# A change to a kernel

A Trainium2 kernel in raw Bass. Each change is traced through the code before it is run; then its result is given, and at the end why.

## The inputs

From the reference program:

~~~python
kernel_name = 'mk_conv_seq_d1_conv_nchw1024_r2_447b41'
_drawn_inputs = setup_inputs
def setup_inputs(seed: int=0):
    np.random.seed(seed)
    _w = jnp.asarray
    def _rec_inputs():
        import jax
        import jax.numpy as jnp
        _gk = jax.random.key(seed)
        x = -4.65e-05 + 0.9999 * jax.random.normal(jax.random.fold_in(_gk, 1), (8, 512, 32, 48), jnp.float32)
        return x
    x = _rec_inputs()
    def _L0_conv_setup():
        import jax, jax.numpy as jnp
        import numpy as np
        EPS = 1e-12
        key = jax.random.key(seed)
        k1, k2, k3, k4 = jax.random.split(key, 4)
        B, C, H, W_sp = (8, 512, 32, 48)
        N = 40
        x = jax.random.normal(k1, (B, C, H, W_sp), dtype=jnp.float32)
        centroids = jax.random.normal(k2, (N, C), dtype=jnp.float32)
        W = jax.random.normal(k3, (C, C), dtype=jnp.float32) * 0.02
        b = jax.random.normal(k4, (C,), dtype=jnp.float32) * 0.02
        return {'x': x, 'centroids': centroids, 'W': W, 'b': b}
    _L0_conv_all = _L0_conv_setup()
    _L0_conv_in = {k: v for k, v in _L0_conv_all.items() if k in ('centroids', 'W', 'b')}
    del _L0_conv_all
    return {'x': x, 'L0_conv_centroids': _L0_conv_in['centroids'], 'L0_conv_W': _L0_conv_in['W'], 'L0_conv_b': _L0_conv_in['b']}
def setup_inputs(seed=0):
    import zlib
    import numpy as np
    out = dict(_drawn_inputs(seed))
    spreads = {}
    factors = {}
    for name, (base, spread) in spreads.items():
        noise = np.random.default_rng([zlib.crc32(name.encode()), seed]).standard_normal(out[name].shape)
        drawn = base * np.exp(spread * noise) if base else spread * noise
        out[name] = jnp.asarray(drawn.astype(out[name].dtype))
    for name, factor in factors.items():
        out[name] = (out[name] * factor).astype(out[name].dtype)
    return out
~~~

## The kernel

This version passes the check below. Parts that the changes do not touch are left out, as marked.

~~~python
from contextlib import ExitStack
import numpy as np
import concourse.bass as bass
from concourse import mybir
F32 = mybir.dt.float32
F32R = mybir.dt.float32r
BF16 = mybir.dt.bfloat16
ALU = mybir.AluOpType
ACT = mybir.ActivationFunctionType
AXIS_X = mybir.AxisListType.X
P = 128
BATCH, C, HW, N = 8, 512, 32 * 48, 40
KC = C // P
UNIT = 512
PARTS = HW // UNIT
UNITS = BATCH * PARTS
TILES = UNIT // P
Q = 4
QT = UNIT // Q
BLK = 32
NPAD = 64
HALF = TILES // 2
COPIES = 3
USED = COPIES * N
NK = P
LAG = 2
LOW = P // 2
EPS = 1e-12
TAIL = UNITS - 1 - PARTS
SPLIT = 2
DIRECT = 3
TURNED = (PARTS + 1, PARTS + 2)
TURNS = ((PARTS + 1, (0,)), (PARTS + 1, (1,)), (PARTS + 1, (2, 3)), (PARTS + 2, (0, 1)), (PARTS + 2, (2, 3)))
KEPT = 5
def wait(eng, sem, value):
    if value > 0:
        eng.wait_ge(sem, value)
def y_on_vector(g, h):
    return g == 0 or (g == 1 or g >= TAIL) and h == 1
def low_on_vector(g, h):
    return (g == 1 or g >= TAIL) and h == 1
def made(on_vector, g, h):
    by_vector = sum(on_vector(*divmod(i, 2)) for i in range(2 * g + h + 1))
    return by_vector, 2 * g + h + 1 - by_vector
def split(g):
    return g > 2 * PARTS and g % PARTS < SPLIT
def splits(g):
    return sum(split(i) for i in range(g + 1))
def sum_order(b):
    return (0, 1, 2) if b == 0 else (1, 2, 0) if b == 1 else (2, 0, 1)
def by_vector(g):
    return sum(i not in TURNED for i in range(PARTS, g + 1))
def blocks_loaded(g):
    return sum(i not in TURNED and (g - i) % 2 == 0 for i in range(PARTS, g + 1))
def folded(g):
    return max(0, g + 1 - DIRECT)
def build(nc, x, cent, w, bias, out):
    ctx = ExitStack()
    with ctx:
        def sb(name, shape, dt):
            return ctx.enter_context(nc.sbuf_tensor(name, shape, dt))
        def ps(name, shape):
            return ctx.enter_context(nc.psum_tensor(name, shape, F32))
        def sem(name):
            return ctx.enter_context(nc.semaphore(name))
        X = [sb(f"x{j}", [P, KC, HW], F32) for j in range(2)]
        XS = [sb(f"xs{j}", [P, C // BLK, QT], F32) for j in range(2)]
        XT = sb("xt", [P, PARTS, TILES, C], F32)
        XR = sb("xr", [P, SPLIT, TILES, C], F32)
        Z = [sb(f"z{j}", [P, KC, UNIT], F32) for j in range(2)]
        SQ = sb("sq", [P, 2, UNIT], F32)
        upper_sum = sb("upper_sum", [LOW, UNIT], F32)
        SHL = sb("shl", [P, UNIT], F32R)
        YH = [sb(f"yh{j}", [P, KC, UNIT], F32R) for j in range(2)]
        YL = [sb(f"yl{j}", [P, KC, UNIT], F32R) for j in range(2)]
        WH = sb("wh", [P, KC, C], F32R)
        WL = sb("wl", [P, KC, C], F32R)
        OUT = [sb(f"o{j}", [P, KC, UNIT], F32) for j in range(2)]
        simS = sb("sims", [P, PARTS, HALF, P], F32)
        oh = sb("oh", [P, PARTS * TILES, NPAD], F32)
        oh3 = sb("oh3", [P, PARTS * TILES, NK], BF16)
        ohT = [sb(f"oht{j}", [NK, HW], BF16) for j in range(2)]
        sumsH = sb("sums_h", [P, C], F32R)
        sumsL = sb("sums_l", [P, C], F32R)
        part = sb("part", [NK, C], BF16)
        G = sb("g", [NK, C], BF16)
        cols = sb("cols", [P, 6], F32)
        count, count1, rcount = (cols[0:NK, j:j + 1] for j in range(3))
        below2, below3 = cols[0:NK, 3:4], cols[0:NK, 4:5]
        warm = cols[:, 5:6]
        best = sb("best", [P, PARTS * TILES], F32)
        rank = sb("rank", [P, PARTS * TILES, N], BF16)
        cT = sb("c_t", [P, KC, NPAD], F32)
        bcol = sb("bcol", [P, KC], F32)
        ident = sb("ident", [P, P], F32)
# ... lines 96 to 103 left out
        craw, csq = SQ[:, 0, :], SQ[:, 1, :]
        column_tiles = (slice(0, N), slice(NPAD, NPAD + N))
        main, gat, fa = ps("main", [P, 2, UNIT]), ps("gat", [P, 2, UNIT]), ps("fa", [P, 2, UNIT])
        al, sumP = ps("al", [P, UNIT]), ps("sump", [P, UNIT])
        simP = [fa[:, 0, 0:256], fa[:, 1, 0:256], fa[:, 0, 256:512]]
        simT = fa[:, :, :].rearrange("p a (s h n) -> p (a s h) n", h=2, n=NPAD)[:, 0:PARTS * TILES, 0:N]
        first = fa[:, 1, 384:384 + PARTS * TILES]
        ohP = fa[:, :, :].rearrange("p a n -> p (a n)").bitcast(BF16)
        second_half = gat[:, 0, 0:UNIT // 2]
        def mean(b):
            return al[0:NK, :] if b == 0 else fa[0:NK, 0, :]
        first_in = [[sem(f"first_in{u}_{k}") for k in range(KC)] for u in range(PARTS)]
        x_in = [[sem(f"x_in{j}_{u}") for u in range(PARTS)] for j in range(2)]
# ... lines 117 to 125 left out
        sims_done, simS_done, simT_done = sem("sims_done"), sem("sims_kept"), sem("simt_done")
        arg_step, oh_done, oh3_done = sem("arg_step"), sem("oh_done"), sem("oh3_done")
        ohP_done, ohT_in, ohT_done = sem("ohp_done"), sem("oht_in"), sem("oht_done")
        tr_done, c_done, cop_done = sem("tr_done"), sem("c_done"), sem("cop_done")
        sumsH_done, sumsL_done = sem("sumsh_done"), sem("sumsl_done")
        moved_done, folded_done = sem("moved_done"), sem("folded_done")
        rc_step, mean_step, rest_step, g_ready = sem("rc_step"), sem("mean_step"), sem("rest_step"), sem("g_ready")
        gat_done, z_done, sq_done = sem("gat_done"), sem("z_done"), sem("sq_done")
        pair_done, s_done, sh_done, sl_done = sem("pair_done"), sem("s_done"), sem("sh_done"), sem("sl_done")
        rest1_done, rest2_done = sem("rest1_done"), sem("rest2_done")
        upper_done, fold_done = sem("upper_done"), sem("fold_done")
        two_done, four_done = sem("two_done"), sem("four_done")
# ... lines 138 to 141 left out
        x_rows = x.rearrange("b (k p) s -> b p k s", p=P)
        x_blocks = x.rearrange("b (m j) s -> b j m s", j=BLK)
        out_rows = out.rearrange("b (k p) s -> b p k s", p=P)
        block = ctx.enter_context(nc.Block())
        def wT(k):
            return (gat[:, 0, :], gat[:, 1, :], main[:, 0, :], main[:, 1, :])[k]
        def span(g):
            return slice(g % PARTS * UNIT, (g % PARTS + 1) * UNIT)
        def pair(h):
            return slice(2 * h, 2 * h + 2)
        def banks(g, h):
            return main if g < LAG and h == 1 else gat
        def squares(g, h):
            if g < DIRECT:
                return (OUT[0][:, :, :], OUT[1][:, :, :], XR[:, 0, :, :])[g][:, pair(h), :]
            return SQ[:, :, :] if h == 0 else gat[:, :, :]
        def turn_bank(tiles):
            first_tile = tiles[0] % HALF
            return (gat, main)[tiles[0] // HALF][:, first_tile:first_tile + len(tiles), :]
        def halfword(words, which):
            return words.rearrange("p t c -> p (t c)").bitcast(BF16).rearrange("p (c w) -> p c w", w=2)[:, :, which]
        def plain(g):
            return g < PARTS or g in TURNED
        def wait_onehot(eng, b):
            if b == 0:
                eng.wait_ge(ohT_done, 1)
            else:
                eng.wait_ge(ohT_in, 16 * b)
        def wait_y(eng, g, h):
            by_vector, by_pool = made(y_on_vector, g, h)
            if y_on_vector(g, h):
                eng.wait_ge(y_dve, by_vector)
            else:
                eng.wait_ge(y_pool, by_pool)
        def wait_low(eng, g, h):
            by_vector, by_pool = made(low_on_vector, g, h)
            if low_on_vector(g, h):
                eng.wait_ge(lo_dve, by_vector)
            else:
                eng.wait_ge(lo_pool, by_pool)
        @block.sync
        def _(sp):
            def load_x(g):
                b, u = divmod(g, PARTS)
                if b >= 2:
                    for h in range(2):
                        wait_y(sp, g - 2 * PARTS, h)
                sp.dma_start(X[b % 2][:, :, span(g)], x_rows[b, :, :, span(g)]).then_inc(x_in[b % 2][u], 16)
            def load_xs(g):
                if blocks_loaded(g) > 1:
                    wait(sp, tr_done, by_vector(g - 2))
                for q in range(Q):
                    at = g % PARTS * UNIT + q * QT
                    sp.dma_start(XS[g % 2][q * BLK:(q + 1) * BLK, :, :], x_blocks[g // PARTS, :, :, at:at + QT]
                                 ).then_inc(xs_in[g % 2], 16)
            def transpose_onehot(b):
                sp.wait_ge(oh3_done, b + 1)
                wait(sp, gat_done, 2 * PARTS * (b - 1))
                sp.dma_start_transpose(ohT[b % 2][:, :].rearrange("n (s i) -> n s i", i=P),
                                       oh3[:, :, :].rearrange("p s n -> p (s n)")).then_inc(ohT_in, 16)
            def store(g):
                sp.wait_ge(relu_done, KC * (g + 1))
                sp.dma_start(out_rows[g // PARTS, :, :, span(g)], OUT[g % 2][:, :, :]).then_inc(out_done[g % 2], 16)
# ... lines 205 to 221 left out
            for g in range(PARTS, UNITS):
                store(g - 3)
                if g + 5 < UNITS:
                    load_x(g + 5)
                if g % PARTS == 1 and g // PARTS + 1 < BATCH:
                    transpose_onehot(g // PARTS + 1)
                if g + 6 < UNITS:
                    load_xs(g + 6)
            store(UNITS - 3)
            store(UNITS - 2)
            g = UNITS - 1
            for o in range(KC - 1):
                sp.wait_ge(relu_done, KC * g + o + 1)
                sp.dma_start(out[BATCH - 1, o * P:(o + 1) * P, span(g)], OUT[g % 2][:, o, :]
                             ).then_inc(out_done[g % 2], 16)
            at, rows = span(g).start, slice((KC - 1) * P, C)
            sp.wait_ge(relu_done, KC * UNITS)
            sp.dma_start(out[BATCH - 1, rows, at:at + UNIT // 2], OUT[g % 2][:, KC - 1, 0:UNIT // 2]
                         ).then_inc(out_done[g % 2], 16)
            sp.wait_ge(last_done, 1)
            sp.dma_start(out[BATCH - 1, rows, at + UNIT // 2:at + UNIT], OUT[g % 2][:, KC - 1, UNIT // 2:UNIT]
                         ).then_inc(out_done[g % 2], 16)
            sp.wait_ge(out_done[1 - g % 2], 16 * (UNITS // 2))
            sp.wait_ge(out_done[g % 2], 16 * (UNITS // 2 + KC))
        @block.gpsimd
        def _(pool):
            pool.memset(ones[:, :].bitcast(F32), 1.0).then_inc(ones_done, 1)
            pool.memset(ident[:, :], 0.0).then_inc(ident_done, 1)
            pool.memset(select0, 0.0).then_inc(ident_done, 1)
            pool.memset(below2[:, :], 0.0).then_inc(ident_done, 1)
            pool.memset(below3[:, :], 0.0).then_inc(ident_done, 1)
            pool.wait_ge(ident_done, 4)
            pool.affine_select(out=ident[:, :], in_=ident[:, :], compare_op=ALU.not_equal, fill=1.0,
                               base=0, pattern=[[-1, P]], channel_multiplier=1).then_inc(ident_done, 1)
            pool.affine_select(out=select_rows, in_=select_rows, compare_op=ALU.not_equal, fill=1.0,
                               base=0, pattern=[[0, COPIES], [-1, N]], channel_multiplier=1).then_inc(ident_done, 1)
            for m, rows in ((below2, N), (below3, 2 * N)):
                pool.affine_select(out=m[:, :], in_=m[:, :], compare_op=ALU.is_gt, fill=-1.0,
                                   base=rows, pattern=[[0, 1]], channel_multiplier=-1).then_inc(const_done, 1)
            pool.wait_ge(ident_done, 6)
            pool.affine_select(out=select_rows, in_=select_rows, compare_op=ALU.not_equal, fill=1.0,
                               base=-NPAD, pattern=[[0, COPIES], [-1, N]], channel_multiplier=1
                               ).then_inc(ident_done, 1)
            pool.tensor_copy(identb[:, :], ident[:, :]).then_inc(const_done, 1)
            pool.wait_ge(ident_done, 7)
            pool.tensor_copy(select[:, :], select0).then_inc(const_done, 1)
            def y_half(g, h):
                if y_on_vector(g, h):
                    return
                pool.wait_ge(za_done, 2 * g + h + 1)
                z = Z[g % 2][:, pair(h), :]
                pool.tensor_tensor(z, z, X[g // PARTS % 2][:, pair(h), span(g)], ALU.add).then_inc(y_pool, 1)
            def low_half(g, h):
                if low_on_vector(g, h):
                    return
                pool.wait_ge(hi_done, 2 * g + h + 1)
                wait(pool, main_done, KC * (g - 1))
                pool.tensor_tensor(YL[g % 2][:, pair(h), :], Z[g % 2][:, pair(h), :],
                                   YH[g % 2][:, pair(h), :].bitcast(F32), ALU.subtract).then_inc(lo_pool, 1)
            def first_rest(g):
                pool.wait_ge(tr_done, by_vector(g))
                xt = XT[:, g % PARTS, :, :]
                pool.tensor_tensor(XR[:, g % PARTS, :, :].rearrange("p t c -> p (t c)"),
                                   xt.rearrange("p t c -> p (t c)"), halfword(xt, 1), ALU.subtract
                                   ).then_inc(rest1_done, 1)
            def add_chunks(g):
                for h in range(2):
                    sq = squares(g, h)
                    pool.wait_ge(sq_done, 2 * g + h + 1)
                    pool.tensor_tensor(sq[:, 0, :], sq[:, 0, :], sq[:, 1, :], ALU.add).then_inc(two_done, 1)
                pool.wait_ge(two_done, 2 * g + 2)
                first_two, last_two = squares(g, 0)[:, 0, :], squares(g, 1)[:, 0, :]
                pool.tensor_tensor(first_two, first_two, last_two, ALU.add).then_inc(four_done, 1)
            add_chunks(0)
            add_chunks(1)
            for g in range(UNITS):
                y_half(g, 0)
                y_half(g, 1)
                low_half(g, 0)
                low_half(g, 1)
                if g + 5 < UNITS and split(g + 5):
                    first_rest(g + 5)
        @block.vector
        def _(dve):
            v_ = nc.vector
            def keep_transposed():
                dve.wait_ge(xp_done, 1)
                v_.tensor_copy(XT[:, 0, 0:HALF, :], gat[:, :, :]).then_inc(xe_dve, 1)
            def transpose_half(g, h):
                M = C // BLK
                blocks = slice(h * M // 2, (h + 1) * M // 2)
                if h == 0:
                    dve.wait_ge(xs_in[g % 2], 16 * Q * blocks_loaded(g))
                    dve.wait_ge(c_done, g // PARTS * PARTS)
                last = v_.transpose(XT[:, g % PARTS, :, :].rearrange("p t (m j) -> p m t j", j=BLK)[:, blocks, :, :],
                                    XS[g % 2][:, blocks, :])
                if h == 1:
                    last.then_inc(tr_done, 1)
            def second_rest(g):
                dve.wait_ge(rest1_done, splits(g))
                xr = XR[:, g % PARTS, :, :]
                v_.tensor_tensor(halfword(xr, 0), xr.rearrange("p t c -> p (t c)"), halfword(xr, 1), ALU.subtract
                                 ).then_inc(rest2_done, 1)
            def best_sims(b):
                dve.wait_ge(simT_done, b + 1)
                wait(dve, oh_done, b)
                v_.tensor_reduce(best[:, :], simT, AXIS_X, ALU.max).then_inc(arg_step, 1)
            def first_best(b):
                shape = [P, PARTS * TILES, N]
                dve.wait_ge(arg_step, 4 * b + 1)
                v_.tensor_tensor(simT, simT, best[:, :].unsqueeze(2).to_broadcast(shape), ALU.is_ge
                                 ).then_inc(arg_step, 1)
                dve.wait_ge(arg_step, 4 * b + 2)
                v_.tensor_tensor(rank[:, :, :], simT, weight[:, :].unsqueeze(1).to_broadcast(shape), ALU.mult
                                 ).then_inc(arg_step, 1)
                dve.wait_ge(arg_step, 4 * b + 3)
                v_.tensor_reduce(first, rank[:, :, :], AXIS_X, ALU.max).then_inc(arg_step, 1)
                dve.wait_ge(arg_step, 4 * b + 4)
                wait(dve, c_done, PARTS * b)
                wait(dve, oh3_done, b)
                v_.tensor_tensor(oh[:, :, 0:N], rank[:, :, :], first.unsqueeze(2).to_broadcast(shape), ALU.is_equal
                                 ).then_inc(oh_done, 1)
            def counts(b):
                dve.wait_ge(ohT_done, b + 1)
                wait(dve, g_ready, b)
                v_.tensor_scalar(count1[:, :], count[:, :], 1.0, None, ALU.max).then_inc(rc_step, 1)
                dve.wait_ge(rc_step, 2 * b + 1)
                v_.reciprocal(rcount[:, :], count1[:, :]).then_inc(rc_step, 1)
            def fold_clusters(b):
                dve.wait_ge(moved_done, b)
                own = sumP[column_tiles[0], :]
                v_.tensor_tensor(own, upper_sum[0:N, :], own, ALU.add).then_inc(folded_done, 1)
            def low_clusters(b):
                dve.wait_ge(sumsH_done, b + 1)
                if b == 0:
                    v_.tensor_tensor(sumsL[:, :], sumP[:, :], sumsH[:, :].bitcast(F32), ALU.subtract
                                     ).then_inc(sumsL_done, 1)
                else:
                    dve.wait_ge(cop_done, b)
                    v_.tensor_tensor(sumsH[column_tiles[1], :], sumP[column_tiles[0], :],
                                     sumsH[column_tiles[0], :].bitcast(F32), ALU.subtract).then_inc(sumsL_done, 1)
            def rest_of_mean(b):
                dve.wait_ge(mean_step, 2 * b + 2)
                v_.scalar_tensor_tensor(out=mean(b), in0=part[:, :], scalar=below2[:, :], in1=mean(b),
                                        op0=ALU.mult, op1=ALU.add).then_inc(rest_step, 1)
                dve.wait_ge(rest_step, 2 * b + 1)
                v_.tensor_copy(part[:, :], mean(b)).then_inc(rest_step, 1)
            def parts_of_mean(b):
                dve.wait_ge(rest_step, 2 * b + 2)
                wait(dve, gat_done, 2 * PARTS * b)
                v_.scalar_tensor_tensor(out=G[:, :], in0=part[:, :], scalar=below3[:, :], in1=mean(b),
                                        op0=ALU.mult, op1=ALU.add).then_inc(g_ready, 1)
            def delta(g, h):
                dve.wait_ge(gat_done, 2 * g + h + 1)
                if g >= 2:
                    wait_low(dve, g - 2, h)
                v_.tensor_tensor(Z[g % 2][:, pair(h), :], banks(g, h)[:, :, :],
                                 X[g // PARTS % 2][:, pair(h), span(g)], ALU.subtract).then_inc(z_done, 1)
            def add_chunks(g, h):
                sq = squares(g, h)
                dve.wait_ge(sq_done, 2 * g + h + 1)
                v_.tensor_tensor(sq[:, 0, :], sq[:, 0, :], sq[:, 1, :], ALU.add).then_inc(two_done, 1)
                if h == 1:
                    dve.wait_ge(two_done, 2 * g + 2)
                    first_two = squares(g, 0)[:, 0, :]
                    v_.tensor_tensor(first_two, first_two, sq[:, 0, :], ALU.add).then_inc(four_done, 1)
            def add_pair(g, j):
                upper = squares(g, 1)
                dve.wait_ge(sq_done, 2 * g + 2)
                place = (SQ[:, 0, :], upper[:, 1, :])[j]
                v_.tensor_tensor(place, SQ[:, j, :], upper[:, j, :], ALU.add).then_inc(pair_done, 1)
            def add_pairs(g):
                upper = squares(g, 1)
                dve.wait_ge(pair_done, 2 * folded(g))
                wait(dve, za_done, 2 * g)
                v_.tensor_tensor(al[:, :], SQ[:, 0, :], upper[:, 1, :], ALU.add).then_inc(s_done, 1)
            def fold(g):
                dve.wait_ge(upper_done, folded(g))
                v_.tensor_tensor(al[0:LOW, :], upper_sum[:, :], al[0:LOW, :], ALU.add).then_inc(fold_done, 1)
            def low_sum(g):
                dve.wait_ge(sh_done, folded(g))
                v_.tensor_tensor(SHL[LOW:P, :], al[0:LOW, :], SHL[0:LOW, :].bitcast(F32), ALU.subtract
                                 ).then_inc(sl_done, 1)
            def scale(g, h):
                dve.wait_ge(exp_done, g + 1)
                z = Z[g % 2][:, pair(h), :]
                v_.tensor_tensor(z, z, al[:, :].unsqueeze(1).to_broadcast([P, 2, UNIT]), ALU.mult
                                 ).then_inc(za_done, 1)
            def y_half(g, h):
                if not y_on_vector(g, h):
                    return
                dve.wait_ge(za_done, 2 * g + h + 1)
                z = Z[g % 2][:, pair(h), :]
                v_.tensor_tensor(z, z, X[g // PARTS % 2][:, pair(h), span(g)], ALU.add).then_inc(y_dve, 1)
            def low_half(g, h):
                if not low_on_vector(g, h):
                    return
                dve.wait_ge(hi_done, 2 * g + h + 1)
                wait(dve, main_done, KC * (g - 1))
                v_.tensor_tensor(YL[g % 2][:, pair(h), :], Z[g % 2][:, pair(h), :],
                                 YH[g % 2][:, pair(h), :].bitcast(F32), ALU.subtract).then_inc(lo_dve, 1)
            def low_weights(k):
                dve.wait_ge(wh_done, k + 1)
                v_.tensor_tensor(WL[:, k, :], wT(k), WH[:, k, :].bitcast(F32), ALU.subtract).then_inc(wl_done, 1)
            v_.memset(cT[:, :, N:NPAD], 0.0).then_inc(cT_done, 1)
            v_.memset(cstat[:, 0:1], 1.0).then_inc(norm_step, 1)
            v_.memset(oh[:, :, :], 0.0).then_inc(const_done, 1)
            v_.memset(oh3[:, :, USED:NK], 0.0).then_inc(const_done, 1)
            for n in range(N):
                last = v_.memset(weight[:, n:n + 1], float(NPAD - n))
            last.then_inc(const_done, 1)
            dve.wait_ge(norm_step, 4)
            s = lambda c: cstat[:, c:c + 1]
# ... lines 435 to 481 left out
            for g in range(PARTS, UNITS):
# ... lines 483 to 491 left out
                y_half(g - 1, 1)
                if beside and p < 2:
                    transpose_half(g + 4, p)
                if beside and p == 2:
                    fold_clusters(b + 1)
                    counts(b + 1)
                add_pair(g, 0)
                if beside and p == 2:
                    low_clusters(b + 1)
                add_pair(g, 1)
                add_pairs(g)
                if beside and p == 0:
                    transpose_half(g + 4, 1)
                fold(g)
                if beside and p == 0:
                    transpose_half(g + 5, 0)
                if beside and p == 2:
                    rest_of_mean(b + 1)
                if beside and p == 1:
                    best_sims(b + 1)
                low_sum(g)
                low_half(g - 1, 1)
                if beside and p == 1:
                    first_best(b + 1)
                if beside and p == 2:
                    parts_of_mean(b + 1)
                    if g + 4 < UNITS:
                        transpose_half(g + 4, 0)
                        transpose_half(g + 4, 1)
                if g + 3 < UNITS and split(g + 3):
                    second_rest(g + 3)
            g = UNITS - 1
            scale(g, 0)
            scale(g, 1)
            y_half(g, 1)
            low_half(g, 1)
            dve.wait_ge(main_done, KC * UNITS + 1)
            v_.tensor_scalar(OUT[g % 2][:, KC - 1, UNIT // 2:UNIT], second_half, bcol[:, KC - 1:KC], 0.0, ALU.add,
                             ALU.max).then_inc(last_done, 1)
        @block.scalar
        def _(act):
            a_ = nc.scalar
            def keep_transposed(u, half):
                act.wait_ge(xp_done, 2 * u + half + 1)
                a_.activation(XT[:, u, HALF * half:HALF * (half + 1), :], (gat, main)[half][:, :, :],
                              ACT.Copy).then_inc(xe_act, 1)
            def keep_turned(step):
                g, tiles = TURNS[step]
                act.wait_ge(xp_done, PARTS * 2 + step + 1)
                a_.activation(XT[:, g % PARTS, tiles[0]:tiles[-1] + 1, :], turn_bank(tiles), ACT.Copy
                              ).then_inc(xe_act, 1)
            def square(g, h):
                act.wait_ge(z_done, 2 * g + h + 1)
                if g < LAG:
                    act.wait_ge(wT_ps, KC)
                    act.wait_ge(const_done, 7)
                elif h == 0:
                    wait(act, s_done, folded(g - 1))
                a_.activation(squares(g, h), Z[g % 2][:, pair(h), :], ACT.Square).then_inc(sq_done, 1)
            def move_upper(g):
                act.wait_ge(s_done, folded(g))
                act.wait_ge(folded_done, min((g + 1) // PARTS, BATCH - 1))
                a_.activation(upper_sum[:, :], al[LOW:P, :], ACT.Copy).then_inc(upper_done, 1)
            def high_sum(g):
                act.wait_ge(fold_done, folded(g))
                wait(act, one_done, g)
                a_.activation(SHL[0:LOW, :], al[0:LOW, :], ACT.Copy).then_inc(sh_done, 1)
            def exp(g):
                act.wait_ge(one_done, g + 1)
                a_.activation(al[:, :], al[:, :], ACT.Exp, scale=-1.0 / C).then_inc(exp_done, 1)
            def high_half(g, h):
                wait_y(act, g, h)
                wait(act, main_done, KC * (g - 1))
                a_.activation(YH[g % 2][:, pair(h), :], Z[g % 2][:, pair(h), :], ACT.Copy).then_inc(hi_done, 1)
            def relu(g, o, cols=slice(0, UNIT)):
                if g < 0:
                    return
                act.wait_ge(main_done, KC * g + o + 1)
                if o == 0:
                    wait(act, out_done[g % 2], 16 * (g // 2))
                a_.activation(OUT[g % 2][:, o, cols], main[:, o % 2, cols], ACT.Relu, bias=bcol[:, o:o + 1]
                              ).then_inc(relu_done, 1)
            def copy_sims(g):
                b, u = divmod(g, PARTS)
                act.wait_ge(sims_done, g + 1)
                wait(act, simT_done, b)
                dst, src = simS[:, u, :, :].rearrange("p t s -> p (t s)"), simP[u]
                if not plain(g):
                    dst = simS[:, u, :, :].rearrange("p t (q i) -> p q t i", q=Q)
                    src = simP[u].rearrange("p (q t i) -> p q t i", q=Q, t=HALF)
                a_.activation(dst, src, ACT.Copy, scale=cstat[:, 6:7]).then_inc(simS_done, 1)
            def copy_onehot(b):
                act.wait_ge(oh_done, b + 1)
                if b > 0:
                    if b == 1:
                        act.wait_ge(ohP_done, 1)
                    else:
                        act.wait_ge(ohT_in, 16 * (b - 1))
                a_.activation(oh3[:, :, 0:USED].rearrange("p s (r n) -> p s r n", r=COPIES), oh[:, :, 0:N].unsqueeze(2).to_broadcast(
                    [P, PARTS * TILES, COPIES, N]), ACT.Copy).then_inc(oh3_done, 1)
            def evacuate_onehot():
                act.wait_ge(ohP_done, 1)
                a_.activation(ohT[0][:, :], ohP[0:NK, 0:HW], ACT.Copy, accum_out=count[:, :]
                              ).then_inc(ohT_done, 1)
            def count_onehot(b):
                wait_onehot(act, b)
                act.wait_ge(simT_done, b + 1)
                wait(act, g_ready, b)
                a_.activation(simS[:, :, :, :].rearrange("p u t s -> p (u t s)").bitcast(BF16)[0:NK, 0:HW],
                              ohT[b % 2][:, :], ACT.Copy, accum_out=count[:, :]).then_inc(ohT_done, 1)
            def copy_sums(b):
                if b == 0:
                    act.wait_ge(c_done, PARTS)
                    a_.activation(sumsH[:, :], sumP[:, :], ACT.Copy).then_inc(sumsH_done, 1)
                else:
                    act.wait_ge(folded_done, b)
                    act.wait_ge(cop_done, b)
                    a_.activation(sumsH[column_tiles[0], :], sumP[column_tiles[0], :], ACT.Copy
                                  ).then_inc(sumsH_done, 1)
            def move_sums(b):
                act.wait_ge(c_done, PARTS * (b + 1))
                wait(act, fold_done, folded(PARTS * b - 2))
                a_.activation(upper_sum[0:N, :], sumP[column_tiles[1], :], ACT.Copy).then_inc(moved_done, 1)
            def scale_means(b):
                act.wait_ge(rc_step, 2 * b + 2)
                act.wait_ge(cop_done, b + 1)
                a_.activation(mean(b), mean(b), ACT.Copy, scale=rcount[:, :]).then_inc(mean_step, 1)
            def high_means(b):
                act.wait_ge(mean_step, 2 * b + 1)
                wait(act, g_ready, b)
                a_.activation(part[:, :], mean(b), ACT.Copy).then_inc(mean_step, 1)
# ... lines 623 to 637 left out
            def high_weights(k):
                act.wait_ge(wT_ps, k + 1)
                a_.activation(WH[:, k, :], wT(k), ACT.Copy).then_inc(wh_done, 1)
# ... lines 641 to 688 left out
            for g in range(PARTS, UNITS):
# ... lines 690 to 708 left out
                else:
# ... lines 710 to 728 left out
                    if beside:
                        high_sum(g)
                    if beside and p == 1:
                        relu(g - 2, 1)
                relu(g - 2, 2)
                if beside and p == 1:
                    copy_onehot(b + 1)
            g = UNITS - 1
            relu(g - 2, 3)
            exp(g)
# ... lines 739 to 748 left out
        def _(pe):
            t_ = nc.tensor
            def similarities(g):
                b, u = divmod(g, PARTS)
                if b > 0:
                    pe.wait_ge(x_in[b % 2][u], 16 * ((b + 1) // 2))
                if b == 1:
                    pe.wait_ge(ohT_done, 1)
                wait(pe, g_ready, b if b > 1 else 0)
                if u == 2:
                    pe.wait_ge(simS_done, PARTS * b + 1)
                rows = X[b % 2]
                for k in range(KC):
                    if b == 0:
                        pe.wait_ge(first_in[u][k], 16)
                    for h in range(2):
                        toks = rows[:, k, span(g)]
                        if plain(g):
                            toks = toks.rearrange("p (t h i) -> p t h i", t=HALF, h=2)[:, :, h, :]
                        else:
                            toks = toks.rearrange("p (q t h i) -> p q t h i", q=Q, t=HALF, h=2)[:, :, :, h, :]
                        last = t_.matmul(simP[u][NPAD * h:NPAD * (h + 1), :], cT[:, k, :], toks,
                                         start=(k == 0), stop=(k == KC - 1))
                last.then_inc(sims_done, 1)
            def transpose_sims(b):
                pe.wait_ge(simS_done, PARTS * (b + 1))
                for u in range(PARTS):
                    for t in range(HALF):
                        s = u * HALF + t
                        last = t_.transpose(fa[:, s // 4, (s % 4) * P:(s % 4 + 1) * P], simS[:, u, t, :], ident[:, :])
                last.then_inc(simT_done, 1)
            def slot(u, t):
                return u * TILES + t
            def transpose_onehot():
                pe.wait_ge(oh3_done, 1)
                for s in range(PARTS * TILES):
                    last = t_.transpose(ohP[0:NK, s * P:(s + 1) * P], oh3[:, s, :], identb[:, :])
                last.then_inc(ohP_done, 1)
            def sum_clusters(b, u):
                opens, closes = u == sum_order(b)[0], u == sum_order(b)[-1]
                if opens:
                    pe.wait_ge(oh_done, b + 1)
                    wait(pe, sumsL_done, b)
                if PARTS * b + u in TURNED:
                    pe.wait_ge(xe_act, KEPT + 3 + 2 * TURNED.index(PARTS * b + u))
                elif b > 0:
                    pe.wait_ge(tr_done, by_vector(PARTS * b + u))
                else:
                    pe.wait_ge(xe_dve, 1)
                    pe.wait_ge(xe_act, 2 * u + 1)
                x_parts, onehot = (XT[:, u, :, :].rearrange("p t c -> p (t c)"),), oh[:, :, :]
                if split(PARTS * b + u):
                    pe.wait_ge(oh3_done, b + 1)
                    pe.wait_ge(rest2_done, splits(PARTS * b + u))
                    x_parts = (halfword(XT[:, u, :, :], 1), halfword(XR[:, u, :, :], 1), halfword(XR[:, u, :, :], 0))
                    onehot = oh3[:, :, 0:NPAD]
                for t in range(HALF):
                    for i, x_part in enumerate(x_parts):
                        for h in range(2):
                            tile = HALF * h + t
                            last = t_.matmul(sumP[NPAD * h:NPAD * (h + 1), :], onehot[:, slot(u, tile), :],
                                             x_part[:, tile * C:(tile + 1) * C],
                                             start=(opens and t == 0 and i == 0),
                                             stop=(closes and t == HALF - 1 and i == len(x_parts) - 1))
                last.then_inc(c_done, 1)
            def add_halves(b):
                pe.wait_ge(sumsH_done, b + 1)
                pe.wait_ge(sumsL_done, b + 1)
                rows = select[:, :]
                last = t_.matmul(mean(b), rows, sumsH[:, :], start=True, stop=(b > 0))
                if b == 0:
                    last = t_.matmul(mean(b), rows, sumsL[:, :], start=False, stop=True)
                last.then_inc(cop_done, 1)
            def gather(g, h):
                b = g // PARTS
                pe.wait_ge(g_ready, b + 1)
                wait_onehot(pe, b)
                if g == 0:
                    pe.wait_ge(wl_done, KC // 2 * (h + 1))
                    if h == 0:
                        pe.wait_ge(xe_act, KEPT + 1)
                elif g < LAG:
                    pe.wait_ge(xe_act, KEPT + 4 + h)
                elif h == 1:
                    pe.wait_ge(z_done, 2 * g + 1)
                elif g == LAG:
                    pe.wait_ge(z_done, 2 * g - 1)
                elif g == DIRECT:
                    pe.wait_ge(z_done, 2 * g)
                else:
                    pe.wait_ge(s_done, folded(g - 1))
                toks = ohT[b % 2][:, span(g)]
                if not plain(g):
                    toks = toks.rearrange("n (t q i) -> n q t i", t=TILES, q=Q)
                for j in range(2):
                    k = 2 * h + j
                    last = t_.matmul(banks(g, h)[:, j, :], G[:, k * P:(k + 1) * P], toks, start=True, stop=True)
                last.then_inc(gat_done, 1)
            def sum_squares(g):
                pe.wait_ge(sh_done, folded(g))
                pe.wait_ge(sl_done, folded(g))
                t_.matmul(al[:, :], ones[:, :], SHL[:, :], start=True, stop=True).then_inc(one_done, 1)
            def sum_squares_direct(g):
                pe.wait_ge(four_done, g + 1)
                wait(pe, za_done, 2 * g)
                t_.matmul(al[:, :], ones[:, :].bitcast(F32), squares(g, 0)[:, 0, :], start=True, stop=True
                          ).then_inc(one_done, 1)
            def convolve(g, o, cols=slice(0, UNIT), ks=range(KC)):
                if ks[0] == 0:
                    wait(pe, relu_done, KC * g + o - 1)
                rows = slice(o * P, (o + 1) * P)
                tile = main[:, o % 2, cols] if cols.start == 0 else second_half
                for k in ks:
                    if o == 0 and k % 2 == 0:
                        pe.wait_ge(hi_done, 2 * g + k // 2 + 1)
                        wait_low(pe, g, k // 2)
                    t_.matmul(tile, WH[:, k, rows], YH[g % 2][:, k, cols], start=(k == 0), stop=False)
                    t_.matmul(tile, WH[:, k, rows], YL[g % 2][:, k, cols], start=False, stop=False)
                    last = t_.matmul(tile, WL[:, k, rows], YH[g % 2][:, k, cols], start=False, stop=(k == KC - 1))
                if ks[-1] == KC - 1:
                    last.then_inc(main_done, 1)
            def transpose_x(u, half):
                if (u, half) == (1, 0):
                    pe.wait_ge(xe_dve, 1)
                elif u > 0:
                    pe.wait_ge(xe_act, 2 * (u - 1) + half)
                for t in range(HALF):
                    at = u * UNIT + (HALF * half + t) * P
                    for k in range(KC):
                        last = t_.transpose((gat, main)[half][:, t, k * P:(k + 1) * P], X[0][:, k, at:at + P],
                                            ident[:, :])
                last.then_inc(xp_done, 1)
            def turn(step):
                g, tiles = TURNS[step]
# ... lines 883 to 888 left out
                for i, t in enumerate(tiles):
                    at = g % PARTS * UNIT + t * P
                    for k in range(KC):
                        last = t_.transpose(turn_bank(tiles)[:, i, k * P:(k + 1) * P], X[1][:, k, at:at + P],
                                            ident[:, :])
                last.then_inc(xp_done, 1)
            def keep_busy(times):
                for _ in range(times):
                    t_.matmul(al[:, 0:P], ones[:, :].bitcast(F32), ones[:, :].bitcast(F32), start=True, stop=True)
            pe.wait_ge(ones_done, 1)
            keep_busy(5)
            pe.wait_ge(ident_done, 5)
            pe.wait_ge(c_in, 16)
            for k in range(KC):
                last = t_.transpose(sumP[:, k * N:(k + 1) * N], craw[0:N, k * P:(k + 1) * P], ident[0:N, 0:N])
            last.then_inc(cT_ps, 1)
            keep_busy(1)
            pe.wait_ge(cT_done, 2)
            def transpose_weights(k):
                pe.wait_ge(w_in, 16)
                pe.wait_ge(xe_act, 4 if k < 2 else 5)
                for o in range(KC):
                    last = t_.transpose(wT(k)[:, o * P:(o + 1) * P], Wraw[:, o, k * P:(k + 1) * P], ident[:, :])
                last.then_inc(wT_ps, 1)
            def high_passes(ks):
                for o in range(2):
                    for k in ks:
                        for weights in (WH, WL):
                            t_.matmul(main[:, o, :], weights[:, k, o * P:(o + 1) * P], YH[0][:, k, :],
                                      start=(k == 0 and weights is WH), stop=False)
            similarities(0)
            transpose_x(0, 0)
# ... lines 921 to 930 left out
            pe.wait_ge(const_done, 7)
            sum_clusters(0, 0)
            sum_clusters(0, 1)
            sum_clusters(0, 2)
            transpose_onehot()
            transpose_weights(2)
            add_halves(0)
            transpose_weights(3)
            pe.wait_ge(x_in[1][1], 16)
            turn(0)
            similarities(3)
            similarities(4)
            gather(0, 0)
            gather(0, 1)
            similarities(5)
            turn(1)
            transpose_sims(1)
            turn(2)
            turn(3)
            turn(4)
            gather(1, 0)
            sum_squares_direct(0)
            gather(1, 1)
            sum_clusters(1, 1)
            sum_clusters(1, 2)
            sum_clusters(1, 0)
            gather(2, 0)
            sum_squares_direct(1)
            pe.wait_ge(z_done, 4)
            pe.wait_ge(hi_done, 1)
            high_passes(range(0, 2))
            pe.wait_ge(hi_done, 2)
            high_passes(range(2, KC))
            add_halves(1)
            for h in range(2):
                wait_low(pe, 0, h)
                for o in range(2):
                    for k in (2 * h, 2 * h + 1):
                        last = t_.matmul(main[:, o, :], WH[:, k, o * P:(o + 1) * P], YL[0][:, k, :],
                                         start=False, stop=(k == KC - 1))
                    if h == 1:
                        last.then_inc(main_done, 1)
            gather(2, 1)
            convolve(0, 2)
            convolve(0, 3)
            for g in range(PARTS, UNITS):
                b, p = divmod(g, PARTS)
                beside = b + 1 < BATCH
                gather(g, 0)
                if beside and p == 2:
                    for u in sum_order(b + 1):
                        sum_clusters(b + 1, u)
                    gather(g, 1)
                    convolve(g - LAG, 0)
                    convolve(g - LAG, 1, ks=range(KC - 1))
                    add_halves(b + 1)
                    convolve(g - LAG, 1, ks=range(KC - 1, KC))
                else:
                    convolve(g - LAG, 0)
                    if g == DIRECT:
                        sum_squares_direct(2)
                    gather(g, 1)
                    if beside and p == 0:
                        similarities(3 * b + 3)
                        similarities(3 * b + 4)
                    if beside and p == 1:
                        similarities(3 * b + 5)
                    convolve(g - LAG, 1)
                if beside and p == 1:
                    transpose_sims(b + 1)
                convolve(g - LAG, 2)
                convolve(g - LAG, 3)
                sum_squares(g)
            for o in range(KC):
                convolve(UNITS - 2, o)
            for o in range(KC - 1):
                convolve(UNITS - 1, o)
            for half in range(2):
                convolve(UNITS - 1, KC - 1, slice(half * UNIT // 2, (half + 1) * UNIT // 2))
def kernel(x, L0_conv_centroids, L0_conv_W, L0_conv_b):
    import concourse.bacc as bacc
# ... lines 1012 to 1021 left out
    args = [nc.dram_tensor(n, a.shape, F32, kind="ExternalInput").ap() for n, a in arrays.items()]
    out = nc.dram_tensor("out", (BATCH, C, HW), F32, kind="ExternalOutput").ap()
    build(nc, *args, out)
    got = run_bass_kernel_spmd(nc, [arrays], core_ids=[0])
    return got.results[0]["out"].reshape(shape)
~~~

## The check

Each version is built for the chip and then run in the instruction-level simulator with its race detector on. The run must end, and the outputs must be finite and agree with the reference within bounds. A version can fail by a data race, a semaphore race, a deadlock, NaN or inf, wrong values, a read of memory that it has not written, or a refusal by the build. The simulator fills memory that was never written with NaN and refuses most reads of bytes that still belong to an earlier tile.

## Change 1, to the kernel above

~~~diff
--- before.py
+++ after.py
@@ -43,11 +43,14 @@
     by_vector = sum(on_vector(*divmod(i, 2)) for i in range(2 * g + h + 1))
     return by_vector, 2 * g + h + 1 - by_vector
 def split(g):
-    return g > 2 * PARTS and g % PARTS < SPLIT
+    return (TILES if g % PARTS < SPLIT else HALF) if g > 2 * PARTS else 0
 def splits(g):
-    return sum(split(i) for i in range(g + 1))
+    return sum(split(i) > 0 for i in range(g + 1))
 def sum_order(b):
-    return (0, 1, 2) if b == 0 else (1, 2, 0) if b == 1 else (2, 0, 1)
+    order = (0, 1, 2) if b == 0 else (1, 2, 0)
+    if b < 2:
+        return [(u, range(HALF)) for u in order]
+    return [(0, range(HALF)), (2, range(1, HALF)), (1, range(HALF)), (2, range(1))]
 def by_vector(g):
     return sum(i not in TURNED for i in range(PARTS, g + 1))
 def blocks_loaded(g):
@@ -67,6 +70,7 @@
         XS = [sb(f"xs{j}", [P, C // BLK, QT], F32) for j in range(2)]
         XT = sb("xt", [P, PARTS, TILES, C], F32)
         XR = sb("xr", [P, SPLIT, TILES, C], F32)
+        XRH = sb("xrh", [P, HALF, C], F32)
         Z = [sb(f"z{j}", [P, KC, UNIT], F32) for j in range(2)]
         SQ = sb("sq", [P, 2, UNIT], F32)
         upper_sum = sb("upper_sum", [LOW, UNIT], F32)
@@ -160,6 +164,8 @@
             return (gat, main)[tiles[0] // HALF][:, first_tile:first_tile + len(tiles), :]
         def halfword(words, which):
             return words.rearrange("p t c -> p (t c)").bitcast(BF16).rearrange("p (c w) -> p c w", w=2)[:, :, which]
+        def rests(u):
+            return XR[:, u, :, :] if u < SPLIT else XRH[:, :, :]
         def plain(g):
             return g < PARTS or g in TURNED
         def wait_onehot(eng, b):
@@ -280,8 +286,8 @@
                                    YH[g % 2][:, pair(h), :].bitcast(F32), ALU.subtract).then_inc(lo_pool, 1)
             def first_rest(g):
                 pool.wait_ge(tr_done, by_vector(g))
-                xt = XT[:, g % PARTS, :, :]
-                pool.tensor_tensor(XR[:, g % PARTS, :, :].rearrange("p t c -> p (t c)"),
+                xt = XT[:, g % PARTS, 0:split(g), :]
+                pool.tensor_tensor(rests(g % PARTS).rearrange("p t c -> p (t c)"),
                                    xt.rearrange("p t c -> p (t c)"), halfword(xt, 1), ALU.subtract
                                    ).then_inc(rest1_done, 1)
             def add_chunks(g):
@@ -319,7 +325,7 @@
                     last.then_inc(tr_done, 1)
             def second_rest(g):
                 dve.wait_ge(rest1_done, splits(g))
-                xr = XR[:, g % PARTS, :, :]
+                xr = rests(g % PARTS)
                 v_.tensor_tensor(halfword(xr, 0), xr.rearrange("p t c -> p (t c)"), halfword(xr, 1), ALU.subtract
                                  ).then_inc(rest2_done, 1)
             def best_sims(b):
@@ -784,8 +790,9 @@
                 for s in range(PARTS * TILES):
                     last = t_.transpose(ohP[0:NK, s * P:(s + 1) * P], oh3[:, s, :], identb[:, :])
                 last.then_inc(ohP_done, 1)
-            def sum_clusters(b, u):
-                opens, closes = u == sum_order(b)[0], u == sum_order(b)[-1]
+            def sum_clusters(b, i):
+                u, pairs = sum_order(b)[i]
+                opens, closes = i == 0, i == len(sum_order(b)) - 1
                 if opens:
                     pe.wait_ge(oh_done, b + 1)
                     wait(pe, sumsL_done, b)
@@ -796,21 +803,23 @@
                 else:
                     pe.wait_ge(xe_dve, 1)
                     pe.wait_ge(xe_act, 2 * u + 1)
-                x_parts, onehot = (XT[:, u, :, :].rearrange("p t c -> p (t c)"),), oh[:, :, :]
-                if split(PARTS * b + u):
-                    pe.wait_ge(oh3_done, b + 1)
-                    pe.wait_ge(rest2_done, splits(PARTS * b + u))
-                    x_parts = (halfword(XT[:, u, :, :], 1), halfword(XR[:, u, :, :], 1), halfword(XR[:, u, :, :], 0))
-                    onehot = oh3[:, :, 0:NPAD]
-                for t in range(HALF):
-                    for i, x_part in enumerate(x_parts):
+                for t in pairs:
+                    tiles = XT[:, u, HALF * t:HALF * (t + 1), :]
+                    x_parts, onehot = (tiles.rearrange("p t c -> p (t c)"),), oh[:, :, :]
+                    if HALF * t < split(PARTS * b + u):
+                        pe.wait_ge(oh3_done, b + 1)
+                        pe.wait_ge(rest2_done, splits(PARTS * b + u))
+                        left = rests(u)[:, HALF * t:HALF * (t + 1), :]
+                        x_parts = (halfword(tiles, 1), halfword(left, 1), halfword(left, 0))
+                        onehot = oh3[:, :, 0:NPAD]
+                    for j, x_part in enumerate(x_parts):
                         for h in range(2):
-                            tile = HALF * h + t
-                            last = t_.matmul(sumP[NPAD * h:NPAD * (h + 1), :], onehot[:, slot(u, tile), :],
-                                             x_part[:, tile * C:(tile + 1) * C],
-                                             start=(opens and t == 0 and i == 0),
-                                             stop=(closes and t == HALF - 1 and i == len(x_parts) - 1))
-                last.then_inc(c_done, 1)
+                            last = t_.matmul(sumP[NPAD * h:NPAD * (h + 1), :], onehot[:, slot(u, HALF * t + h), :],
+                                             x_part[:, h * C:(h + 1) * C],
+                                             start=(opens and t == pairs[0] and j == 0),
+                                             stop=(closes and t == pairs[-1] and j == len(x_parts) - 1))
+                if closes or b < 2 or u < SPLIT:
+                    last.then_inc(c_done, 1)
             def add_halves(b):
                 pe.wait_ge(sumsH_done, b + 1)
                 pe.wait_ge(sumsL_done, b + 1)
@@ -951,9 +960,8 @@
             gather(1, 0)
             sum_squares_direct(0)
             gather(1, 1)
-            sum_clusters(1, 1)
-            sum_clusters(1, 2)
-            sum_clusters(1, 0)
+            for i in range(PARTS):
+                sum_clusters(1, i)
             gather(2, 0)
             sum_squares_direct(1)
             pe.wait_ge(z_done, 4)
@@ -978,8 +986,8 @@
                 beside = b + 1 < BATCH
                 gather(g, 0)
                 if beside and p == 2:
-                    for u in sum_order(b + 1):
-                        sum_clusters(b + 1, u)
+                    for i in range(len(sum_order(b + 1))):
+                        sum_clusters(b + 1, i)
                     gather(g, 1)
                     convolve(g - LAG, 0)
                     convolve(g - LAG, 1, ks=range(KC - 1))
~~~

### Trace

1. The diff, hunk by hunk (TILES = 4, HALF = 2, PARTS = 3, UNITS = 24, SPLIT = 2).
 - `split(g)` becomes a tile count: 4 for u = 0, 1 and 2 for u = 2, when g > 6. `splits` counts nonzero values.
 - `sum_order` returns (u, pairs) entries, four of them for b >= 2.
 - `XRH` is a new SBUF buffer, [128, 2, 512] fp32, and `rests(u)` picks `XR` or `XRH`.
 - `first_rest` (Pool) and `second_rest` (Vector) use `rests`.
 - `sum_clusters(b, i)` has a new tile-to-half map, per-pair operands, per-pair waits on `oh3_done` and `rest2_done`, and a conditional `c_done`.
 - The two call sites on PE loop over i.

2. Space. Bytes per partition for the printed buffers: X 49152, XS 16384, XT 24576, XR 16384, XRH 4096, Z 16384, SQ 4096, upper_sum 2048, SHL 2048, YH and YL 32768, WH and WL 16384, OUT 16384. These come to 200704. Then simS, oh and oh3 add 9216, ohT 6144, sumsH and sumsL 4096, part and G 2048, and the small ones (cols 24, best 48, rank 960, cT 1024, bcol 16, ident 512) 2584. The total is 224792. The buffers of lines 96 to 103 are left out, and so are the builder's arguments. The Trainium skill's SBUF page gives 224 KiB active, 229376 bytes, so at most 4584 remain for the hidden buffers. The earlier version already held 220696 in printed buffers, more than the 208 KiB left after a full descriptor scratch, so the full scratch is evidently not reserved. The printed lines show no overflow, though the total cannot be closed.

3. Tile map and shapes. For pair t, `tiles = XT[:, u, 2t:2t+2, :]` flattens to [128, 1024]. Half h takes columns h*512 to (h+1)*512, and the one-hot is `slot(u, 2t + h)`. Data tile and one-hot tile agree: for t = 1, h = 0 both are tile 2. Which tile lands in which half of `sumP` changes, but the halves are added later by `select` or `fold_clusters`, so the sum is unaffected.

4. Does u = 2 ever index `XRH` beyond its two tiles? For t = 0, 0 < 2 holds and `rests(2)[:, 0:2]` is used. For t = 1, 2 < 2 is false and fp32 `XT` with `oh` is used. Pool writes 1024 elements from `XT[:, 2, 0:2, :]`, matching `XRH`. The first reader comes after its writer through `rest1_done` and `rest2_done`. In bounds, and written before it is read.

5. Accumulation flags. At b = 2 the order is (0,[0,1]), (2,[1]), (1,[0,1]), (2,[0]). `start` is set at i = 0, t = 0, j = 0 for each half, which occupy different quadrants. `stop` is set at i = 3, t = 0, j = 2. One open and one close per half.

6. Is `c_done` still three per batch? At b = 2: i = 0 (u = 0) increments, i = 1 (u = 2, not closing) does not, i = 2 (u = 1) does, i = 3 closes and does. So 6 becomes 9 for batch 2, and the 9 arrives only with the very last matmul of i = 3. `transpose_half` waits `g // PARTS * PARTS`, so `XT`, and through `tr_done` also `XRH`, is not overwritten before the previous batch has been read.

7. Pool's new work. `first_rest(8)` runs at Pool trip g = 3, after `low_half(3, 1)`, and waits `tr_done >= by_vector(8)` = 4 (units 3, 6, 7, 8). Vector finishes `transpose_half(8, 1)` in trip g = 4 (p = 1, g + 4 = 8). Can Vector get there with Pool held? The printed work ahead of it in trip 4 is `y_half(3, 1)`, which for g = 3 is Pool's and returns. Lines 483 to 491 are left out; a `delta(4, h)` there would wait on the low half of unit 2, which Pool passed earlier. No cycle appears here in the printed lines.

8. When is `rest2_done` raised for u = 2? The unchanged Vector call is `if g + 3 < UNITS and split(g + 3): second_rest(g + 3)`, the last statement of a trip. For unit 7 it is trip 4, giving `rest2_done` = 1. For unit 8 it is the end of trip 5, giving 2. The new PE wait for unit 8 asks `splits(8)` = 2 (units 7 and 8). So PE must be released by the end of Vector trip 5.

9. Where does PE ask for it? In PE trip g = 5 (b = 1, p = 2) the loop runs `sum_clusters(2, i)`. Entry i = 0 is unit 6, not split. Entry i = 1 is unit 8 with t = 1, fp32, and no `rest2_done` wait. Entry i = 2 is unit 7 and needs `rest2_done` >= 1, met by trip 4. Entry i = 3 is unit 8 with t = 0 and executes `pe.wait_ge(rest2_done, 2)`. Only the end of Vector trip 5 provides that.

10. Can Vector reach the end of trip 5 without that entry? In trip 5 p = 2 and `beside` holds, so before the end Vector runs `fold_clusters(b + 1)`, that is `fold_clusters(2)`: `dve.wait_ge(moved_done, 2)`. `moved_done` is raised only by `move_sums`, one increment per batch from batch 1, so 2 requires `move_sums(2)`. That begins `act.wait_ge(c_done, PARTS * (b + 1))`, which is `c_done >= 9`. By step 6 the ninth increment is the closing matmul of i = 3, behind PE's wait of step 9.

11. The circle: PE holds at `rest2_done >= 2`; ACT holds at `c_done >= 9`; Vector holds at `moved_done >= 2` inside trip 5; `second_rest(8)` lies after that on Vector's in-order queue. Could an unseen line raise the semaphore earlier? The printed call already covers every split unit once, and a second call would break the `splits` count; the diff also adds no call and moves none. Before the change the latest split unit of a batch was u = 1, served at the end of trip p = 1, ahead of `fold_clusters`. That margin does not exist for u = 2.

12. Remaining places. `oh3_done >= 3` is raised by `copy_onehot(2)` at ACT trip 4, so that wait is met. At b = 1 nothing is split and the order (1, 2, 0) stands, so trips 3 and 4 are unaffected.

13. Weighing. The space total stays under the active limit as far as printed, and shapes, flags and `c_done` counts hold. The cycle of step 11 involves four fixed in-order waits and is met on every schedule at trip 5. The forecast is that the engines stop there for ever, before any output comparison.

Verdict before the run: it deadlocks (chance of passing: 3 in 100).

### Result

The version deadlocked.

~~~text
DeadlockException: Deadlock detected!
simulate(): machine quiescent with 17 timeline(s) still parked — deadlock:
  Core 0: PE waits for DVE, DVE waits for PE.
  Core 0: PE is stuck at I-2970 (Matmult, kernel.py:817): rest2_done (Sem166) is 1 and must be >= 2. DVE I-847 (TensorTensor, kernel.py:329) would add 1, but comes 21 instructions after I-812, where DVE is stuck; 15 more instructions would add to it.
  Core 0: DVE is stuck at I-812 (EventSemaphore, just before kernel.py:384): gat_done (Sem158) is 11 and must be >= 12. PE I-2980 (Matmult, kernel.py:854) would add 1, but comes 8 instructions after I-2970, where PE is stuck; 36 more instructions would add to it.
  Core 0: ACT is stuck at I-1688 (EventSemaphore, just before kernel.py:620): c_done (Sem148) is 8 and must be >= 9. PE I-2975 (Matmult, kernel.py:817) would add 1, but comes 5 instructions after I-2970, where PE is stuck; 15 more instr
~~~

## Trying a fix

Steps 8 and 9 name it: I-2970 at `rest2_done` 1 of 2. Vector parks before step 10's place, at I-812, `gat_done` 11 of 12, in `delta(5, 1)`; ACT matches, before the message is cut. `second_rest(8)` must come by the end of Vector trip 4.

~~~diff
--- before.py
+++ after.py
@@ -525,6 +525,8 @@
                         transpose_half(g + 4, 0)
                         transpose_half(g + 4, 1)
-                if g + 3 < UNITS and split(g + 3):
+                if p < SPLIT and g + 3 < UNITS and split(g + 3):
                     second_rest(g + 3)
+                if p == 1 and g + 4 < UNITS and split(g + 4):
+                    second_rest(g + 4)
             g = UNITS - 1
             scale(g, 0)
~~~

Units 7 and 8 are both served at the end of Vector trip 4, before `delta(5, 1)`; later batches follow the same pattern, each unit once and in order, so the `splits` counts hold. The new risk is the wait for `first_rest(8)`: Pool trip 3 needs `hi_done` 8, likely raised early in ACT trip 4, whose lines are left out. No space is added. A pass is likely. Chance of passing: 88 in 100.

The patched version passed the check.

The passing run confirms the order fix and the unchanged `splits` counts; it was not run on a chip. "Must come by the end of Vector trip 4" is too narrow: any place on Vector's queue serves that comes before the blocked `gat_done` wait, after `transpose_half(8, 1)` and the other Vector work that `first_rest(8)` needs, and after `second_rest(7)`, so that the `splits` counts hold. That `hi_done` is raised early in ACT trip 4 was a guess at left-out lines. The patch cures the fault and keeps the change, but Vector now waits for `first_rest(8)` a trip earlier.

## Why change 1 failed

The rule comes from the code: each engine runs its own stream in order, so a wait never ends if its increment lies behind a wait that needs work which the waiting engine issues after its own wait. Here `gather(5, 1)` comes after `sum_clusters(2, 3)` on PE, and `second_rest(8)` comes after `delta(5, 1)` on Vector.

Before the change the same call served units up to u = 1, by the end of trip p = 1.

On a chip (not run) these waits could not be met either; the Trainium skill's debugging-hangs page names unsatisfiable waits as a cause of hangs.

The trace in hindsight. The forecast of a deadlock was right. Steps 8 and 9 decided it.

Step 11 is false in "Vector holds at `moved_done >= 2` inside trip 5": Vector stopped before `fold_clusters(2)`. That later wait would also have blocked, so the order fault stands.

Step 13's "four fixed in-order waits" is false: step 11 lists three, and the reported loop is PE and DVE, with ACT held by PE.

Step 12's "trips 3 and 4 are unaffected" does not hold for Pool: by step 7 the change adds `first_rest(8)` to Pool's trip 3.

Steps 7 and 10 lean on left-out calls, of `delta` and `move_sums`. The run settles step 2's open total: the build finished. The patched version passed, so the check found no second fault behind the deadlock.

To carry over. When a change gives one more unit to a prepare-then-consume pair on two engines, check for the new unit that the producer's call precedes every wait of its engine that needs, directly or through another engine, work that the consumer issues after its own wait.
